# A change to a kernel

A Trainium2 kernel in raw Bass. Each change is traced through the code before it is run; then its result is given, and at the end why.

## The inputs

From the reference program:

~~~python
kernel_name = 'mk_gnn_ffn_d2_gnn_r8_e70db1'
~~~

The reference program's inputs, by name, type and shape:

~~~text
x: float32 [6250, 256]
src: int32 [206250]
dst: int32 [206250]
edge_type_500: int32 [206250]
L0_gnn_W1: float32 [256, 256]
L0_gnn_W2: float32 [256, 256]
L0_gnn_b: float32 [256]
L0_ffn_weight: float32 [256, 256]
L0_ffn_bias: float32 [256]
L1_gnn_relation_emb: float32 [500, 256]
L1_gnn_msg_w: float32 [4, 64, 64]
L1_gnn_msg_b: float32 [4, 64]
L1_gnn_upd_w: float32 [4, 64, 64]
L1_gnn_upd_b: float32 [4, 64]
L1_gnn_gate_w: float32 [1, 256]
L1_gnn_gate_b: float32 [1]
L1_ffn_attention_mask: float32 [8, 1, 1, 512]
L1_ffn_wr: float32 [256, 1]
L1_ffn_br: float32 [1]
L1_ffn_w1: float32 [256, 1024]
L1_ffn_b1: float32 [1024]
L1_ffn_w2: float32 [1024, 256]
L1_ffn_b2: float32 [256]
~~~

## The kernel

This version passes the check below. Parts that the changes do not touch are left out, as marked.

~~~python
import concourse.bass as bass
from concourse import mybir
from contextlib import ExitStack
F32 = mybir.dt.float32
BF16 = mybir.dt.bfloat16
F16 = mybir.dt.float16
I32 = mybir.dt.int32
ALU = mybir.AluOpType
ACT = mybir.ActivationFunctionType
AX = mybir.AxisListType.X
P = 128
N = 6250
D = 256
E = 206250
R = 500
H = 1024
NB = -(-N // P)
TAIL = N - (NB - 1) * P
TILES = -(-E // P)
SC = -(-(TILES + NB) // P)
SLOTS = SC * P
FULLC = E // (P * P)
RESTT = (E - FULLC * P * P) // P
RESTE = E - FULLC * P * P - RESTT * P
W = 260
DW = D + 1
PAD_SRC = NB * P - 1
PAD_DST = 1 << 13
HT = H // P
FI = NB // 2 + 1
RING = 16
LEAD = 2
RK = 4
RP = R // RK
REL = RING // 2
HALF = REL // 2
IT = SLOTS // RING
HG = 16
TOP = N // 2 - 1
BITS = 31
EPS = 1e-5
SK = 4
U = 7
G = 8
class Chain:
    def __init__(self, eng, sem):
        self.eng, self.sem, self.base, self.n = eng, sem, 0, 0
    def __call__(self, ins):
        self.n += 1
        ins.then_inc(self.sem, 1)
        self.eng.wait_ge(self.sem, self.base + self.n)
    def issue(self, ins):
        self.n += 1
        ins.then_inc(self.sem, 1)
        return self.base + self.n
    def need(self, mark):
        self.eng.wait_ge(self.sem, mark)
    def enter(self, step, per):
        self.start, self.per = (self.base, self.n), per
        self.base, self.n = self.start[0] + self.start[1] + step * per, 0
    def leave(self, steps):
        assert self.n == self.per, (self.n, self.per)
        self.base, self.n = self.start[0] + self.start[1] + steps * self.per, 0
def program(nc, x, src, dst, etype, w1_0, w2_0, b_0, wf, bf, rel, msg_w, msg_b, upd_w, upd_b,
            gate_w, gate_b, wr, br, w1, b1, w2, b2, out):
    ctx = ExitStack()
    with ctx:
        def sb(name, shape, dt=F32):
            return ctx.enter_context(nc.sbuf_tensor(name, shape, dt))
        def sem(name):
            return ctx.enter_context(nc.semaphore(name))
        edges_d = nc.dram_tensor("edges_d", (SLOTS, 3 * P), I32).ap()
        t1_d = nc.dram_tensor("t1_d", (NB * P, W), F32).ap()
        t2_d = nc.dram_tensor("t2_d", (NB * P, W), F32).ap()
        types_d = nc.dram_tensor("types_d", (SLOTS, P), F16).ap()
        rel_d = nc.dram_tensor("rel_d", (2 * IT, P, HALF * DW), F32).ap()
        relw_d = nc.dram_tensor("relw_d", (R, DW), F32).ap()
        acc_d = nc.dram_tensor("acc_d", (NB * P, W), F32).ap()
        X = sb("X", [P, NB, D])
        accf = sb("accf", [P, NB * W])
        work = sb("work", [P, RING * W + REL * DW + RING * P // 2 + RK * REL * P // 2])
        srci = sb("srci", [P, SLOTS + RING], I32)
        dstf = sb("dstf", [P, SLOTS])
        brow = sb("brow", [1, SLOTS], I32)
        idxs = sb("idxs", [P, RING], I32)
        sel = sb("sel", [P, 4, P])
        acc = accf[:, :].rearrange("p (b w) -> p b w", w=W)
        gath = work[:, 0:RING * W].rearrange("p (k w) -> p k w", w=W)
# ... lines 89 to 112 left out
        hlo = srci[:, :].bitcast(BF16)[:, 0:SLOTS]
        hhi = srci[:, :].bitcast(BF16)[:, SLOTS:2 * SLOTS]
        lo_i = slot_f[:, :, 0:P].bitcast(I32)
        hi_i = dstf[:, :].bitcast(I32).rearrange("p (c e) -> p c e", e=P)
        o = 2 * H
        f1 = work[:, 0:o].rearrange("p (t n) -> p t n", t=2)
        f2 = work[:, o:o + HT * D].rearrange("p (t n) -> p t n", t=HT)
        o += HT * D
        hid = work[:, o:o + 2 * HT * 2 * P].rearrange("p (r t n) -> p r t n", r=2, t=HT)
        relb = sb("relb", [P, 3, RK, DW + 1], BF16)
        tid = sb("tid", [P, RK])
        gw = sb("gw", [P, D])
        gprod = sb("gprod", [P, 2, D])
        gb = sb("gb", [P, 1])
        glog = sb("glog", [P, RK])
        ident = sb("ident", [P, P])
        ones = sb("ones", [P, P])
        iof = sb("iof", [P, P])
        iob = sb("iob", [P, P], BF16)
        zb = sb("zb", [P, P], BF16)
        pidx = sb("pidx", [P, SC])
# ... lines 134 to 141 left out
        zts = sb("zts", [P, 2, 2 * D])
# ... lines 143 to 146 left out
        sm0 = sb("sm0", [P, NB])
        sm1 = sb("sm1", [P, NB])
# ... lines 149 to 175 left out
        b1s = sb("b1s", [P, HT])
        b2s = sb("b2s", [P, D])
        tri = sb("tri", [P, P])
        valid = sb("valid", [P, NB])
        score = sb("score", [P, NB])
        keyed = sb("keyed", [P, NB])
        flag = sb("flag", [P, NB])
        tie = sb("tie", [P, NB])
        pick = sb("pick", [P, NB])
        shift = sb("shift", [P, BITS], I32)
        bit = sb("bit", [P, BITS], I32)
        bitf = sb("bitf", [P, BITS])
        found = sb("found", [P, 1], I32)
        trial = sb("trial", [P, 1], I32)
        step = sb("step", [P, 1], I32)
        hits = sb("hits", [P, 1])
        sign = sb("sign", [P, 1])
        want = sb("want", [P, 1])
        thr = sb("thr", [P, 1])
        need = sb("need", [P, 1])
        def bank(name):
            return ctx.enter_context(nc.psum_tensor(name, [P, 512], F32))
        psE = ctx.enter_context(nc.psum_tensor("psE", [P, 4, 512], F32))
        psT = ctx.enter_context(nc.psum_tensor("psT", [P, 2, 512], F32))
        psY = ctx.enter_context(nc.psum_tensor("psY", [P, 2, 512], F32))
# ... lines 201 to 258 left out
        s_hits = sem("s_hits")
        s_total = sem("s_total")
        s_fz = sem("s_fz")
        s_ftp = sem("s_ftp")
        s_fts = sem("s_fts")
        s_hp = sem("s_hp")
        s_hs = sem("s_hs")
        s_fy = sem("s_fy")
        s_fc = sem("s_fc")
        s_fo = sem("s_fo")
        s_out = sem("s_out")
        s_prv = sem("s_prv")
        s_relw = sem("s_relw")
        s_relwd = sem("s_relwd")
        s_uzero = sem("s_uzero")
        s_uacc = sem("s_uacc")
        s_uload = [sem(f"s_uload{k}") for k in range(SK)]
        s_urows = [sem(f"s_urows{k}") for k in range(SK)]
        s_uold = [sem(f"s_uold{k}") for k in range(SK)]
        s_uput = [sem(f"s_uput{k}") for k in range(SK)]
# ... lines 279 to 288 left out
        def _(sp):
# ... lines 290 to 300 left out
            sp.dma_start(X[:, 0:NB - 1, :], x[0:(NB - 1) * P, :].rearrange("(b p) d -> p b d", p=P)).then_inc(s_x, 16)
            sp.dma_start(X[0:TAIL, NB - 1, :], x[(NB - 1) * P:N, :]).then_inc(s_x, 16)
            sp.wait_ge(s_raw, 16 * 9)
            sp.dma_start(src_t, raw[:, :, :]).then_inc(s_ed, 16)
            sp.dma_start(prv[1:P, :].bitcast(I32), raw[0:P - 1, :, 2 * P - 1],
                         allow_slow_non_contiguous=True).then_inc(s_prv, 16)
            sp.dma_start(prv[0:1, 1:SC].bitcast(I32), raw[P - 1:P, 0:SC - 1, 2 * P - 1],
                         allow_slow_non_contiguous=True).then_inc(s_prv, 16)
            sp.dma_start(w1s[:, :, :], w1_0.rearrange("(t p) n -> p t n", p=P)).then_inc(s_w, 16)
            sp.dma_start(w2s[:, :, :], w2_0.rearrange("(t p) n -> p t n", p=P)).then_inc(s_w, 16)
# ... lines 311 to 316 left out
            for t, a in ((b0s, b_0), (bfs, bf)):
                sp.dma_start(t[:, :], a.rearrange("(o d) -> o d", o=1).broadcast_to([P, D])).then_inc(s_w, 16)
            sp.dma_start(b2s[:, :], b2.rearrange("(o d) -> o d", o=1).broadcast_to([P, D])).then_inc(s_w, 16)
            sp.dma_start(wrs[:, :], wr.rearrange("d o -> o d").broadcast_to([P, D])).then_inc(s_w, 16)
            sp.dma_start(brs[:, :], br.rearrange("(o d) -> o d", o=1).broadcast_to([P, 1])).then_inc(s_w, 16)
            sp.dma_start(b1s[:, :], b1.rearrange("(t p) -> p t", p=P), allow_slow_non_contiguous=True).then_inc(s_w, 16)
            for t, a in ((mbs, msg_b), (ubs, upd_b)):
# ... lines 324 to 333 left out
            def table(layer, dram):
                for c in range(NB // 7):
                    sp.wait_ge(s_trow, layer * NB + 7 * (c + 1))
                    sp.dma_start(dram.rearrange("(b p) w -> p b w", p=P)[:, 7 * c:7 * c + 7, :],
                                 acc[:, 7 * c:7 * c + 7, :]).then_inc(s_td, 16)
            def load_types(p, i, h):
                sp.wait_ge(s_oht, p * 2 * IT + 2 * i + h + 1)
                sp.dma_start(types_w[0:RP, h, :], types_d[bass.ds(RING * i + REL * h, REL), :].rearrange(
                    "(o s) e -> o (s e)", o=1).broadcast_to([RP, REL * P])).then_inc(s_tb[h], 16)
            def store_rows(i, h):
                sp.wait_ge(s_relc, 4 + REL * i + HALF * h + HALF)
                sp.dma_start(rel_d[bass.ds(2 * i + h, 1), :, :].rearrange("o p w -> (o p) w"),
                             relg[:, h, :, :].rearrange("p k w -> p (k w)")).then_inc(s_rst[h], 16)
            def stored(i, h):
                sp.wait_ge(s_rst[h], 16 * i + 16)
                sp.sem_inc(s_rfree, 1)
            def load_rows(i, h):
                sp.wait_ge(s_prod, RING * i + REL * h)
                sp.dma_start(relg[:, h, :, :].rearrange("p k w -> p (k w)"),
                             rel_d[bass.ds(2 * i + h, 1), :, :].rearrange("o p w -> (o p) w")).then_inc(s_rl[h], 16)
            def unordered(layer):
                sp.load(any_drop, unsorted[0:1, 0:1])
                with sp.If_ne(any_drop, 0):
                    sp.wait_ge(s_uzero, layer + 1)
                    sp.dma_start(acc_d.rearrange("(b p) w -> p b w", p=P), acc[:, :, :]).then_inc(s_uacc, 16)
                    sp.wait_ge(s_uacc, 32 * layer + 16)
                    with sp.Fori(0, SLOTS // SK) as i:
                        for k in range(SK):
                            t = SK * i + k
                            edge = edges_d[bass.ds(t, 1), :]
                            sp.dma_start(u_edge, edge.rearrange("o (n e) -> (o e) n", e=P),
                                         allow_slow_non_contiguous=True).then_inc(s_uload[k], 16)
                            sp.dma_start(u_dst, edge[:, P:2 * P].broadcast_to([P, P])).then_inc(s_uload[k], 16)
                            sp.wait_ge(s_uput[k], 16 * (layer * (SLOTS // SK) + i) + 16)
                            sp.sem_inc(s_utile, 1)
                    sp.dma_start(acc[:, :, :], acc_d.rearrange("(b p) w -> p b w", p=P)).then_inc(s_uacc, 16)
                    sp.wait_ge(s_uacc, 32 * layer + 32)
            any_drop = sp.alloc_register("any_drop_sp")
# ... lines 372 to 400 left out
                load_types(1, i + 1, 0)
                load_rows(i + 1, 0)
                load_types(1, i + 1, 1)
                load_rows(i + 1, 1)
            unordered(1)
            sp.wait_ge(s_add, 2 * SLOTS + 4)
            sp.wait_ge(s_oht, 2 * 2 * IT + 2)
            sp.dma_start(f1, w1.rearrange("(t p) n -> p t n", p=P)).then_inc(s_fw, 16)
            sp.dma_start(f2, w2.rearrange("(t p) n -> p t n", p=P)).then_inc(s_fw, 16)
            for c in range(NB // 7):
                sp.wait_ge(s_fo, 2 + 7 * (c + 1))
                b0, full = 7 * c, min(7 * c + 7, NB - 1)
                sp.dma_start(out[b0 * P:full * P, :].rearrange("(b p) d -> p b d", p=P), acc[:, b0:full, 0:D]).then_inc(s_out, 16)
            sp.dma_start(out[(NB - 1) * P:N, :], acc[0:TAIL, NB - 1, 0:D]).then_inc(s_out, 16)
            sp.wait_ge(s_out, 16 * (NB // 7 + 1))
        @block.gpsimd
        def _(pool):
            pool.memset(ident[:, :], 0.0).then_inc(s_pool, 1)
            pool.memset(ones[:, :], 1.0).then_inc(s_const, 1)
            pool.iota(iof[:, :], [[1, P]], base=0, channel_multiplier=0, allow_small_or_imprecise_dtypes=True).then_inc(s_const, 1)
            pool.iota(iob[:, :], [[1, P]], base=0, channel_multiplier=0, allow_small_or_imprecise_dtypes=True).then_inc(s_const, 1)
            pool.iota(pidx[:, :], [[P, SC]], base=0, channel_multiplier=1, allow_small_or_imprecise_dtypes=True).then_inc(s_const, 1)
            pool.memset(zb[:, :], 0.0).then_inc(s_const, 1)
            pool.memset(tri[:, :], 1.0).then_inc(s_pool, 1)
            pool.iota(valid[:, :], [[P, NB]], base=0, channel_multiplier=1, allow_small_or_imprecise_dtypes=True).then_inc(s_const, 1)
            pool.iota(shift[:, :], [[-1, BITS]], base=BITS - 1, channel_multiplier=0).then_inc(s_const, 1)
            pool.iota(tid[:, :], [[RP, RK]], base=0, channel_multiplier=1, allow_small_or_imprecise_dtypes=True).then_inc(s_const, 1)
            pool.wait_ge(s_pool, 2)
            pool.affine_select(out=tri[:, :], in_=tri[:, :], compare_op=ALU.is_gt, fill=0.0, base=0,
# ... lines 430 to 434 left out
            for c in range(SC):
                pool.indirect_dma_start(slot_i[:, c, :], None, edges_d,
                                        bass.IndirectOffsetOnAxis(ap=tpi[:, c:c + 1], axis=0)).then_inc(s_slot, 16)
            pool.wait_ge(s_cvf, SC)
            pool.tensor_tensor(slot_f[:, :, 2 * P:3 * P], slot_f[:, :, 2 * P:3 * P],
                               bp128[:, :].unsqueeze(2).broadcast_to([P, SC, P]), ALU.subtract).then_inc(s_cv, 1)
            pool.wait_ge(s_hl, 1)
            with pool.Fori(0, SLOTS // HG // 2) as i:
                for r in range(2):
                    n = 2 * i + r
                    pool.wait_ge(s_ohh, n + 1)
                    pool.tensor_tensor(dist[:, r, :, :], hhi[:, bass.ds(HG * n, HG)].unsqueeze(2).broadcast_to([P, HG, NB]),
                                       iob[:, 0:NB].unsqueeze(1).broadcast_to([P, HG, NB]), ALU.subtract).then_inc(s_dist, 1)
            def gathers(i, layer, table):
                first = layer * SLOTS
                for k in range(RING):
                    if k % 8 == 0:
                        pool.wait_ge(s_idx, layer * (2 * IT + 2) + k // 8 + 1 + 2 * i)
                    pool.wait_ge(s_mm, first + k + 1 + RING * i)
                    pool.sem_inc(s_turn, 1)
                    pool.wait_ge(s_td, 16 * (NB // 7) * (1 + layer))
                    pool.indirect_dma_start(gath[:, k, :], None, table, bass.IndirectOffsetOnAxis(
                        ap=idxs[:, k:k + 1], axis=0)).then_inc(s_g[k], 16)
            any_drop = pool.alloc_register("any_drop_pool")
            def unordered(layer, table):
                pool.load(any_drop, unsorted[0:1, 0:1])
                with pool.If_ne(any_drop, 0):
                    with pool.Fori(0, SLOTS // SK) as i:
                        for k in range(SK):
                            n = layer * (SLOTS // SK) + i
                            pool.wait_ge(s_uload[k], 32 * n + 32)
                            pool.sem_inc(s_turn, 1)
                            pool.wait_ge(s_td, 16 * (NB // 7) * (1 + layer))
                            pool.indirect_dma_start(u_rows, None, table, bass.IndirectOffsetOnAxis(
                                ap=u_edge[:, 0:1], axis=0)).then_inc(s_urows[k], 16)
                            if layer == 1:
                                pool.wait_ge(s_relwd, 16)
                                pool.indirect_dma_start(u_rel[:, 0:DW], None, relw_d, bass.IndirectOffsetOnAxis(
                                    ap=u_edge[:, 2:3], axis=0)).then_inc(s_urows[k], 16)
                            pool.wait_ge(s_uto, layer * SLOTS + SK * i + k + 1)
                            pool.sem_inc(s_turn, 1)
                            pool.wait_ge(s_uacc, 32 * layer + 16)
                            pool.indirect_dma_start(u_old, None, acc_d, bass.IndirectOffsetOnAxis(
                                ap=u_edge[:, 1:2], axis=0)).then_inc(s_uold[k], 16)
                            pool.wait_ge(s_uadd, layer * SLOTS + SK * i + k + 1)
                            pool.sem_inc(s_turn, 1)
                            pool.wait_ge(s_uacc, 32 * layer + 16)
                            pool.indirect_dma_start(acc_d, bass.IndirectOffsetOnAxis(ap=u_edge[:, 1:2], axis=0),
                                                    u_old, None).then_inc(s_uput[k], 16)
            with pool.Fori(0, IT) as i:
                gathers(i, 0, t1_d)
            unordered(0, t1_d)
            with pool.Fori(0, IT) as i:
                gathers(i, 1, t2_d)
            unordered(1, t2_d)
        @block.tensor
        def _(pe):
            pe.sem_inc(s_hmm, 2)
            pe.sem_inc(s_st, 2)
            pe.sem_inc(s_mm, RING)
            pe.sem_inc(s_rel, REL)
            pe.sem_inc(s_ztp, 2)
            pe.sem_inc(s_y, 2)
            pe.sem_inc(s_ftp, 2)
            pe.sem_inc(s_fy, 2)
# ... lines 500 to 507 left out
            pe.wait_ge(s_cnt, 1)
            nc.tensor.matmul(psY[:, 1, 0:NB + 1], ones[:, :], cnt[:, :], start=True, stop=True).then_inc(s_lo, 1)
            pe.wait_ge(s_tp, 1)
            nc.tensor.transpose(psE[0:SC, 3, 0:P], bp[:, :], ident[:, :]).then_inc(s_bt, 1)
            nc.tensor.matmul(psY[:, 0, 0:NB], zb[:, :], zb[:, 0:NB], start=True, stop=False)
            with pe.Fori(0, SLOTS // HG // 2) as i:
                for r in range(2):
# ... lines 515 to 519 left out
                    ins.then_inc(s_hmm, 1)
            nc.tensor.matmul(psY[:, 0, 0:NB], zb[:, :], zb[:, 0:NB], start=False, stop=True).then_inc(s_hist, 1)
            pe.wait_ge(s_cv, 1)
            for c in range(SC):
# ... lines 524 to 565 left out
            def unordered(layer):
                pe.load(any_drop, unsorted[0:1, 0:1])
                with pe.If_ne(any_drop, 0):
                    with pe.Fori(0, SLOTS // SK) as i:
                        for k in range(SK):
                            n = layer * SLOTS + SK * i + k
                            pe.wait_ge(s_usel, n + 1)
                            if layer == 0:
                                pe.wait_ge(s_urows[k], 16 * i + 16)
                            else:
                                pe.wait_ge(s_uprod, SK * i + k + 1)
                            nc.tensor.matmul(psE[:, 0, 0:DW], sel[:, 0, :], u_rows[:, 0:DW],
                                             start=True, stop=True).then_inc(s_umm, 1)
            def dense(stage, nk, weights):
                first = stage * NB
                def turn(n, par, gap=1):
                    pe.wait_ge(s_z, n + 3)
                    pe.wait_ge(s_zts, n + gap)
                    for t in range(nk):
                        ins = nc.tensor.transpose(psT[:, par, t * P:t * P + P], zst[:, par, t * P:t * P + P], ident[:, :])
                    ins.then_inc(s_ztp, 1)
                def product(n, par, gap=1):
                    pe.wait_ge(s_zts, n + 3)
                    pe.wait_ge(s_yo, n + gap)
                    for t in range(nk):
                        ins = nc.tensor.matmul(psY[:, par, 0:D], zts[:, par, t * P:t * P + P], weights(t),
                                               start=(t == 0), stop=(t == nk - 1))
                    ins.then_inc(s_y, 1)
# ... lines 594 to 613 left out
            pe.wait_ge(s_zts, 2 * NB + 2)
            pe.wait_ge(s_yo, 2 * NB + 2)
            edge_pass(1)
            unordered(1)
            dense(2, 2, lambda t: wt[:, 1, t, :])
            dense(3, 2, lambda t: wt[:, 2, t, :])
            with pe.Fori(0, BITS + 2) as i:
                pe.wait_ge(s_hits, i + 1)
                nc.tensor.matmul(psE[:, 0, 0:1], ones[:, :], hits[:, :], start=True, stop=True).then_inc(s_total, 1)
            pe.wait_ge(s_hits, BITS + 3)
            nc.tensor.matmul(psE[:, 1, 0:NB], tri[:, :], tie[:, :], start=True, stop=True)
            nc.tensor.matmul(psE[:, 2, 0:NB], ones[:, :], tie[:, :], start=True, stop=True).then_inc(s_total, 1)
            def turn(m, par, blocks=2):
                pe.wait_ge(s_fz, m + 3)
                pe.wait_ge(s_fts, m + 1)
                for t in range(2):
                    for q in range(blocks):
                        ins = nc.tensor.transpose(psT[:, par, (2 * t + q) * P:(2 * t + q) * P + P],
                                                  zst[:, par, q * D + t * P:q * D + t * P + P], ident[:, :])
                ins.then_inc(s_ftp, 1)
            def feed(m, par, blocks=2):
                w = blocks * P
                pe.wait_ge(s_fts, m + 3)
                for ht in range(HT):
                    pe.wait_ge(s_hs, HT * m + ht + 1)
                    for t in range(2):
                        ins = nc.tensor.matmul(psE[:, ht % 4, 0:w], f1[:, t, ht * P:ht * P + P],
                                               zts[:, par, 2 * t * P:2 * t * P + w], start=(t == 0), stop=(t == 1))
                    ins.then_inc(s_hp, 1)
                for q in range(blocks):
                    pe.wait_ge(s_fc, 2 * m + q + 1)
                    for ht in range(HT):
                        pe.wait_ge(s_hs, HT * m + ht + 5)
                        ins = nc.tensor.matmul(psY[:, q, 0:D], hid[:, par, ht, q * P:q * P + P], f2[:, ht, :],
                                               start=(ht == 0), stop=(ht == HT - 1))
                    ins.then_inc(s_fy, 1)
            pe.wait_ge(s_fw, 32)
            turn(0, 0)
# ... lines 652 to 656 left out
            turn(FI - 2, 1)
            feed(FI - 3, 0)
            turn(FI - 1, 0, 1)
            feed(FI - 2, 1)
            feed(FI - 1, 0, 1)
        @block.scalar
        def _(act):
            act.sem_inc(s_sc, 2)
            act.sem_inc(s_zts, 2)
            act.sem_inc(s_fts, 2)
            act.sem_inc(s_hs, 4)
            act.sem_inc(s_relc, 4)
            act.sem_inc(s_ohh, 2)
            act.wait_ge(s_const, 10)
            act.wait_ge(s_sq, 1)
            nc.scalar.activation(glog[0:RP, :], glog[0:RP, :], ACT.Sigmoid, bias=gb[0:RP, :]).then_inc(s_sqd, 1)
            act.wait_ge(s_slot, 16 * SC)
            act.wait_ge(s_hl, 1)
            for c in range(SC):
                nc.scalar.copy(slot_f[:, c, P:3 * P], slot_i[:, c, 0:2 * P]).then_inc(s_cvf, 1)
            nc.scalar.copy(types_h, slot_i[:, :, 2 * P:3 * P]).then_inc(s_typ, 1)
            with act.Fori(0, SLOTS // HG // 2) as i:
                for r in range(2):
# ... lines 680 to 688 left out
            for c in range(SC):
                act.wait_ge(s_st, c + 3)
                nc.scalar.copy(srci[:, bass.ts(c, P)], psT[:, c % 2, 0:P])
                nc.scalar.copy(dstf[:, bass.ts(c, P)], psT[:, c % 2, P:2 * P]).then_inc(s_sc, 1)
            act.wait_ge(s_sq, 2)
            nc.scalar.activation(degu[:, :], degu[:, :], ACT.Sqrt).then_inc(s_sqd, 1)
            act.wait_ge(s_sq, 3)
            nc.scalar.activation(rstd[:, :], rstd[:, :], ACT.Sqrt).then_inc(s_sqd, 1)
            def edge_pass(layer):
                def indices(i, h):
                    act.wait_ge(s_mm, layer * SLOTS + 8 * h + 8 + RING * i)
                    nc.scalar.copy(idxs[:, 8 * h:8 * h + 8], srci[:, bass.ds(RING * i + 8 * h, 8)]).then_inc(s_idx, 1)
                indices(0, 0)
                indices(0, 1)
                with act.Fori(0, IT) as i:
                    for h in range(2):
                        if layer == 0:
                            act.wait_ge(s_rfree, 2 * i + h + 1)
                            for j in range(HALF):
                                m = REL * i + HALF * h + j
                                act.wait_ge(s_rel, REL + m + 1)
                                nc.scalar.copy(relg[:, h, j, :], psR[j][:, 0:DW]).then_inc(s_relc, 1)
                        indices(i + 1, h)
            def dense(stage, nk):
                def copy(n, par, gap=1):
                    act.wait_ge(s_ztp, n + 3)
                    act.wait_ge(s_y, n + gap)
                    nc.scalar.copy(zts[:, par, 0:nk * P], psT[:, par, 0:nk * P]).then_inc(s_zts, 1)
                copy(stage * NB, 0, gap=2)
                with act.Fori(0, (NB - 1) // G) as i:
                    for k in range(G):
                        copy(stage * NB + 1 + G * i + k, (k + 1) % 2)
# ... lines 721 to 730 left out
            act.wait_ge(s_sq, 7)
            nc.scalar.activation(rstd[:, :], rstd[:, :], ACT.Sqrt).then_inc(s_sqd, 1)
            edge_pass(1)
            dense(2, 2)
            dense(3, 2)
            act.wait_ge(s_sq, 8)
            nc.scalar.activation(rstd[:, :], rstd[:, :], ACT.Sqrt).then_inc(s_sqd, 1)
            def feed(m, par, blocks=2):
                w = blocks * P
                act.wait_ge(s_ftp, m + 3)
                act.wait_ge(s_fy, 2 * m + 1)
                nc.scalar.copy(zts[:, par, :].rearrange("p (t n) -> p t n", t=2)[:, :, 0:w],
                               psT[:, par, :].rearrange("p (t n) -> p t n", t=2)[:, :, 0:w]).then_inc(s_fts, 1)
                for ht in range(HT):
                    act.wait_ge(s_hp, HT * m + ht + 1)
                    nc.scalar.activation(hid[:, par, ht, 0:w], psE[:, ht % 4, 0:w], ACT.Gelu_apprx_tanh,
                                         bias=b1s[:, ht:ht + 1]).then_inc(s_hs, 1)
            with act.Fori(0, FI // 2) as i:
                feed(2 * i, 0)
                feed(2 * i + 1, 1)
            feed(FI - 1, 0, 1)
        @block.vector
        def _(dve):
# ... lines 754 to 757 left out
            def root(t, ahead):
                roots[0] += 1
                ahead.then_inc(s_sq, 1)
                dve.wait_ge(s_sqd, roots[0] + 1)
                link(v.reciprocal(t, t))
            dve.sem_inc(s_add, 4)
            dve.sem_inc(s_z, 2)
            dve.sem_inc(s_yo, 2)
            dve.sem_inc(s_fz, 2)
            dve.sem_inc(s_fo, 2)
            dve.sem_inc(s_fc, 2)
            dve.sem_inc(s_oht, 2)
            dve.sem_inc(s_prod, 8)
            v.memset(X[:, NB - 1, :], 0.0)
            v.memset(raw[:, FULLC, 0:P], PAD_SRC)
            v.memset(raw[:, FULLC, P:2 * P], PAD_DST)
            v.memset(raw[:, FULLC, 2 * P:3 * P], 0).then_inc(s_pad, 1)
            dve.wait_ge(s_w, 16 * (3 + 32 + 8))
            for m in (1, 2):
# ... lines 777 to 795 left out
            link(ins)
            v.memset(prv[0:1, 0:1].bitcast(I32), 0).then_inc(s_relw, 1)
            for part in range(3):
                link(v.tensor_copy(relb[0:q, part, :, 0:DW], rel_sb[0:q, :, :]))
# ... lines 800 to 803 left out
            dve.wait_ge(s_wt, 1)
            v.tensor_copy(wt[:, :, :, :].rearrange("p m t i -> p m (t i)"), psE[:, 0:3, :]).then_inc(s_wc, 1)
            def moments():
                link(v.tensor_tensor(sm0[:, :], st[:, :, 1], st[:, :, 4], ALU.add))
                link(v.tensor_scalar(mean[:, :], sm0[:, :], 0.5, None, ALU.mult))
                link(v.tensor_tensor(sm0[:, :], st[:, :, 1], st[:, :, 4], ALU.subtract))
                link(v.tensor_tensor(sm0[:, :], sm0[:, :], sm0[:, :], ALU.mult))
                link(v.tensor_tensor(sm1[:, :], st[:, :, 2], st[:, :, 5], ALU.add))
                link(v.tensor_scalar(sm1[:, :], sm1[:, :], 1.0 / D, EPS, ALU.mult, ALU.add))
                root(rstd[:, :], v.scalar_tensor_tensor(rstd[:, :], sm0[:, :], 0.25, sm1[:, :], ALU.mult, ALU.add))
            def normed(out, b):
                return v.tensor_scalar(out, X[:, b, :], mean[:, bass.ds(b, 1)], rstd[:, bass.ds(b, 1)],
                                       ALU.subtract, ALU.mult)
# ... lines 817 to 875 left out
                def one_hots(i, h):
                    dve.wait_ge(s_tb[h], 16 * (layer * IT + i + 1))
                    dve.wait_ge(s_rel, layer * REL * IT + REL * i + HALF * h + HALF)
                    for t in range(RK):
                        ins = v.tensor_scalar(oht[0:RP, h, t, :, :], types[0:RP, h, layer, :, :], tid[0:RP, t:t + 1],
                                              None, ALU.is_equal)
                    ins.then_inc(s_oht, 1)
# ... lines 883 to 920 left out
            def unordered(layer):
                dve.load(any_drop, unsorted[0:1, 0:1])
                with dve.If_ne(any_drop, 0):
                    v.memset(accf[:, :], 0.0).then_inc(s_uzero, 1)
                    with dve.Fori(0, SLOTS // SK) as i:
                        for k in range(SK):
                            n = layer * SLOTS + SK * i + k
                            dve.wait_ge(s_uload[k], 32 * (layer * (SLOTS // SK) + i) + 32)
                            v.tensor_copy(u_dstf, u_dst)
                            v.tensor_copy(u_own, u_edge[:, 1:2]).then_inc(s_uown, 1)
                            dve.wait_ge(s_uown, n + 1)
                            v.tensor_scalar(u_edge[:, 1:2], u_edge[:, 1:2], PAD_SRC, None, ALU.min).then_inc(s_uto, 1)
                            v.tensor_scalar(sel[:, 0, :], u_dstf, u_own, None, ALU.is_equal).then_inc(s_usel, 1)
                            if layer == 1:
                                dve.wait_ge(s_urows[k], 16 * (SLOTS // SK) + 32 * i + 32)
                                v.tensor_tensor(u_rows[:, 0:DW], u_rows[:, 0:DW], u_rel[:, 0:DW],
                                                ALU.mult).then_inc(s_uprod, 1)
                            dve.wait_ge(s_uold[k], 16 * (layer * (SLOTS // SK) + i) + 16)
                            dve.wait_ge(s_umm, n + 1)
                            v.tensor_tensor(u_old[:, 0:DW], u_old[:, 0:DW], psE[:, 0, 0:DW], ALU.add).then_inc(s_uadd, 1)
                    dve.wait_ge(s_uacc, 32 * layer + 32)
# ... lines 942 to 961 left out
            def freed(stage, j):
                dve.wait_ge(s_ztp, stage * NB + j + 1)
            def product(stage, j):
                dve.wait_ge(s_y, stage * NB + j + 3)
            def taken(stage, j):
                dve.wait_ge(s_yo, stage * NB + j + 3)
            def settle():
                link(v.memset(glog[:, 0:1], 0.0))
            def rows0(j, r):
                deg_j = degu[:, bass.ds(j, 1)]
                v.scalar_tensor_tensor(zst[:, r, 0:D], acc[:, j, 0:D], deg_j, tmp[:, r, :], ALU.mult, ALU.add)
                v.scalar_tensor_tensor(zst[:, r, D:2 * D], acc[:, j, 0:D], deg_j, tmp[:, r, :],
                                       ALU.mult, ALU.mult).then_inc(s_z, 1)
            def squares(j):
                v.scalar_tensor_tensor(sqj[:, :], acc[:, j, 0:D], 1.0, acc[:, j, 0:D], ALU.mult, ALU.mult,
                                       accum_out=ssq[:, bass.ds(j, 1)])
# ... lines 978 to 1014 left out
            def rows1(j, r):
                normed(zst[:, r, 0:D], j).then_inc(s_z, 1)
            def moments_of(j):
                v.bn_stats(st[:, j, :], X[:, j, :])
            def step1(j, r, first=False, left=G):
                if left > 1:
                    freed(1, j + 2)
                    rows1(j + 2, r)
                product(1, j)
                v.tensor_tensor(gprod[:, r, :], psY[:, r, 0:D], bfs[:, :], ALU.add).then_inc(s_yo, 1)
                taken(1, j)
                v.tensor_tensor(X[:, j, :], X[:, j, :], gprod[:, r, :], ALU.add)
                if not first:
                    moments_of(j - 1)
# ... lines 1029 to 1035 left out
            with dve.Fori(0, NB // U) as i:
                for k in range(U):
                    b = U * i + k
                    v.tensor_scalar(acc[:, b, 0:D], X[:, b, :], mean[:, bass.ds(b, 1)], rdeg[:, bass.ds(b, 1)],
                                    ALU.subtract, ALU.mult).then_inc(s_trow, 1)
            dve.wait_ge(s_td, 2 * 16 * (NB // 7))
            v.memset(accf[:, :], 0.0).then_inc(s_zero, 1)
            dve.wait_ge(s_zero, 2)
            edge_pass(1)
            dve.wait_ge(s_add, 2 * SLOTS + 4)
            unordered(1)
            def rows2(j, r):
                v.tensor_copy(zst[:, r, 0:D], acc[:, j, 0:D]).then_inc(s_z, 1)
            def step2(j, r, first=False, left=G):
                if left > 1:
                    freed(2, j + 2)
                    rows2(j + 2, r)
                normed(tmp[:, r, :], j)
                product(2, j)
                v.scalar_tensor_tensor(gprod[:, r, :], mbs[:, :], acc[:, j, D:DW], psY[:, r, 0:D],
                                       ALU.mult, ALU.add).then_inc(s_yo, 1)
                taken(2, j)
                v.scalar_tensor_tensor(acc[:, j, 0:D], gprod[:, r, :], inq[:, bass.ds(j, 1)], tmp[:, r, :],
                                       ALU.mult, ALU.add)
            sweep(2, rows2, step2)
            settle()
            def step3(j, r, first=False, left=G):
                if left > 1:
                    freed(3, j + 2)
                    rows2(j + 2, r)
                product(3, j)
                v.tensor_tensor(gprod[:, r, :], psY[:, r, 0:D], ubs[:, :], ALU.add).then_inc(s_yo, 1)
                taken(3, j)
                xj = X[:, j, :].rearrange("p (c a) -> p c a", a=4)
                v.tensor_tensor(xj, xj, gprod[:, r, :].rearrange("p (a c) -> p c a", a=4), ALU.add)
                if not first:
                    moments_of(j - 1)
# ... lines 1073 to 1080 left out
                    ins = normed(acc[:, U * i + k, 0:D], U * i + k)
                link(ins)
                for k in range(U):
                    v.scalar_tensor_tensor((junk if k < 4 else junk2)[:, k % 4, :], acc[:, U * i + k, 0:D], 1.0, wrs[:, :],
                                           ALU.mult, ALU.mult, accum_out=score[:, bass.ds(U * i + k, 1)])
                link.leave(NB // U)
            settle()
            link(v.tensor_scalar(valid[:, :], valid[:, :], float(N), None, ALU.is_lt))
            link(v.tensor_scalar(score[:, :], score[:, :], brs[:, :], None, ALU.add))
            v.memset(trial[:, :], 1)
            v.memset(found[:, :], 0)
            link(v.memset(thr[:, :], 0.0))
            link(v.tensor_tensor(bit[:, :], trial[:, :].broadcast_to([P, BITS]), shift[:, :], ALU.logical_shift_left))
            link(v.tensor_copy(bitf[:, :], bit[:, :]))
            v.scalar_tensor_tensor(flag[:, :], score[:, :], thr[:, :], valid[:, :], ALU.is_ge, ALU.mult,
                                   accum_out=hits[:, :]).then_inc(s_hits, 1)
            dve.wait_ge(s_total, 1)
            link(v.tensor_scalar(need[:, :], psE[:, 0, 0:1], float(TOP), None, ALU.is_ge))
            v.tensor_scalar(sign[:, :], need[:, :], 2.0, -1.0, ALU.mult, ALU.add)
            link(v.tensor_scalar(want[:, :], need[:, :], float(2 * TOP - N - 1), float(N - TOP + 1), ALU.mult, ALU.add))
            link(v.tensor_scalar(keyed[:, :], score[:, :], sign[:, :], None, ALU.mult))
            with dve.Fori(0, BITS) as i:
                link.enter(i, 3)
                link(v.tensor_tensor(trial[:, :], found[:, :], bit[:, bass.ds(i, 1)], ALU.bitwise_or))
                v.scalar_tensor_tensor(flag[:, :], keyed[:, :], trial[:, :].bitcast(F32), valid[:, :], ALU.is_ge, ALU.mult,
                                       accum_out=hits[:, :]).then_inc(s_hits, 1)
                dve.wait_ge(s_total, i + 2)
                link(v.scalar_tensor_tensor(step[:, :], psE[:, 0, 0:1], want[:, :], bitf[:, bass.ds(i, 1)],
                                            ALU.is_ge, ALU.mult))
# ... lines 1110 to 1112 left out
            v.scalar_tensor_tensor(pick[:, :], score[:, :], thr[:, :], valid[:, :], ALU.is_gt, ALU.mult,
                                   accum_out=hits[:, :]).then_inc(s_hits, 1)
            dve.wait_ge(s_total, BITS + 2)
            v.tensor_scalar(need[:, :], psE[:, 0, 0:1], -1.0, float(TOP), ALU.mult, ALU.add)
            v.scalar_tensor_tensor(tie[:, :], score[:, :], thr[:, :], valid[:, :], ALU.is_equal, ALU.mult).then_inc(s_hits, 1)
            dve.wait_ge(s_total, BITS + 3)
            link(v.tensor_copy(sm0[:, :], psE[:, 2, 0:NB]))
            link(v.tensor_tensor_scan(sm1[:, :], ones[:, 0:NB], sm0[:, :], 0.0, ALU.mult, ALU.add))
            link(v.tensor_tensor(sm1[:, :], sm1[:, :], sm0[:, :], ALU.subtract))
            link(v.tensor_tensor(sm1[:, :], sm1[:, :], psE[:, 1, 0:NB], ALU.add))
            link(v.scalar_tensor_tensor(sm1[:, :], sm1[:, :], need[:, :], tie[:, :], ALU.is_lt, ALU.mult))
            link(v.tensor_tensor(pick[:, :], pick[:, :], sm1[:, :], ALU.add))
            link(v.tensor_tensor(pick[:, :], pick[:, :], score[:, :], ALU.mult))
            def rows(m, r, blocks=2):
                dve.wait_ge(s_ftp, m + 1)
                v.tensor_copy(zst[:, r, 0:blocks * D].rearrange("p (q d) -> p q d", d=D),
                              acc[:, bass.ds(2 * m, blocks), 0:D]).then_inc(s_fz, 1)
            def finish(m, blocks=2):
                for q in range(blocks):
                    dve.wait_ge(s_fy, 2 * m + q + 3)
                    v.tensor_tensor(gprod[:, q, :], psY[:, q, 0:D], b2s[:, :], ALU.add).then_inc(s_fc, 1)
                dve.wait_ge(s_fc, 2 * m + blocks + 2)
                for q in range(blocks):
                    b = 2 * m + q
                    ins = v.scalar_tensor_tensor(gprod[:, q, :], gprod[:, q, :], pick[:, bass.ds(b, 1)], X[:, b, :],
                                                 ALU.mult, ALU.add)
                link(ins)
                for q in range(blocks):
                    b = 2 * m + q
                    v.tensor_tensor(acc[:, b, 0:D], gprod[:, q, :], acc[:, b, 0:D], ALU.add).then_inc(s_fo, 1)
                dve.wait_ge(s_fo, 2 * m + blocks + 2)
            rows(0, 0)
            with dve.Fori(0, FI // 2 - 1) as i:
                link.enter(i, 2)
                rows(2 * i + 1, 1)
                finish(2 * i)
                rows(2 * i + 2, 0)
                finish(2 * i + 1)
                link.leave(FI // 2 - 1)
            rows(FI - 2, 1)
            finish(FI - 3)
            rows(FI - 1, 0, 1)
            finish(FI - 2)
            finish(FI - 1, 1)
_INS = ['x', 'src', 'dst', 'edge_type_500', 'L0_gnn_W1', 'L0_gnn_W2', 'L0_gnn_b', 'L0_ffn_weight', 'L0_ffn_bias',
        'L1_gnn_relation_emb', 'L1_gnn_msg_w', 'L1_gnn_msg_b', 'L1_gnn_upd_w', 'L1_gnn_upd_b', 'L1_gnn_gate_w',
        'L1_gnn_gate_b', 'L1_ffn_wr', 'L1_ffn_br', 'L1_ffn_w1', 'L1_ffn_b1', 'L1_ffn_w2', 'L1_ffn_b2']
def kernel(**inputs):
    import numpy as _np
    import concourse.bacc as _bacc
    from concourse.bass_utils import run_bass_kernel_spmd as _run
    nc = _bacc.Bacc("TRN2", target_bir_lowering=False, num_devices=1)
    arrays, args = {}, []
    for name in _INS:
        a = _np.ascontiguousarray(inputs[name])
        arrays[f"in_{name}"] = a
        args.append(nc.dram_tensor(f"in_{name}", a.shape, mybir.dt.from_np(a.dtype), kind="ExternalInput").ap())
    args.append(nc.dram_tensor("out_0", (N, D), F32, kind="ExternalOutput").ap())
# ... lines 1171 to 1174 left out
~~~

## The check

Each version is built for the chip and then run in the instruction-level simulator with its race detector on. The run must end, and the outputs must be finite and agree with the reference within bounds. A version can fail by a data race, a semaphore race, a deadlock, NaN or inf, wrong values, a read of memory that it has not written, or a refusal by the build. The simulator fills memory that was never written with NaN and refuses most reads of bytes that still belong to an earlier tile.

## Change 1, to the kernel above

~~~diff
--- before.py
+++ after.py
@@ -27,7 +27,6 @@
 PAD_SRC = NB * P - 1
 PAD_DST = 1 << 13
 HT = H // P
-FI = NB // 2 + 1
 RING = 16
 LEAD = 2
 RK = 4
@@ -37,6 +36,10 @@
 IT = SLOTS // RING
 HG = 16
 TOP = N // 2 - 1
+CB = -(-TOP // P)
+CTAIL = TOP - (CB - 1) * P
+FI = CB // 2 + 1
+OUT_OF_REACH = 1 << 13
 BITS = 31
 EPS = 1e-5
 SK = 4
@@ -76,6 +79,7 @@
         rel_d = nc.dram_tensor("rel_d", (2 * IT, P, HALF * DW), F32).ap()
         relw_d = nc.dram_tensor("relw_d", (R, DW), F32).ap()
         acc_d = nc.dram_tensor("acc_d", (NB * P, W), F32).ap()
+        h_d = nc.dram_tensor("h_d", (NB * P, W), F32).ap()
         X = sb("X", [P, NB, D])
         accf = sb("accf", [P, NB * W])
         work = sb("work", [P, RING * W + REL * DW + RING * P // 2 + RK * REL * P // 2])
@@ -119,6 +123,14 @@
         f2 = work[:, o:o + HT * D].rearrange("p (t n) -> p t n", t=HT)
         o += HT * D
         hid = work[:, o:o + 2 * HT * 2 * P].rearrange("p (r t n) -> p r t n", r=2, t=HT)
+        o = 2 * H + HT * D
+        place_lo = work[:, o:o + NB * P // 2].bitcast(BF16).rearrange("p (b l) -> p b l", l=P)
+        o += NB * P // 2
+        place_w = work[:, o:o + NB * CB].bitcast(BF16).rearrange("p (b q h) -> p b q h", q=2, h=CB)
+        o += NB * CB
+        place_hi = work[:, o:o + NB * CB // 2 + 1].bitcast(BF16)[:, 0:NB * CB].rearrange("p (b h) -> p b h", h=CB)
+        hg = accf[:, 0:CB * W].rearrange("p (c w) -> p c w", w=W)
+        base = X[:, 0:CB, :]
         relb = sb("relb", [P, 3, RK, DW + 1], BF16)
         tid = sb("tid", [P, RK])
         gw = sb("gw", [P, D])
@@ -182,6 +194,10 @@
         flag = sb("flag", [P, NB])
         tie = sb("tie", [P, NB])
         pick = sb("pick", [P, NB])
+        place = sb("place", [P, NB], I32)
+        part_i = sb("part_i", [P, 2, NB], I32)
+        part_b = sb("part_b", [P, 2, NB], BF16)
+        picked = sb("picked", [P, CB], I32)
         shift = sb("shift", [P, BITS], I32)
         bit = sb("bit", [P, BITS], I32)
         bitf = sb("bitf", [P, BITS])
@@ -266,6 +282,15 @@
         s_fy = sem("s_fy")
         s_fc = sem("s_fc")
         s_fo = sem("s_fo")
+        s_hrow = sem("s_hrow")
+        s_hd = sem("s_hd")
+        s_xh = sem("s_xh")
+        s_place = sem("s_place")
+        s_list = sem("s_list")
+        s_picked = sem("s_picked")
+        s_h = [sem(f"s_h{k}") for k in range(4)]
+        s_base = [sem(f"s_base{k}") for k in range(4)]
+        s_put = sem("s_put")
         s_out = sem("s_out")
         s_prv = sem("s_prv")
         s_relw = sem("s_relw")
@@ -407,12 +432,15 @@
             sp.wait_ge(s_oht, 2 * 2 * IT + 2)
             sp.dma_start(f1, w1.rearrange("(t p) n -> p t n", p=P)).then_inc(s_fw, 16)
             sp.dma_start(f2, w2.rearrange("(t p) n -> p t n", p=P)).then_inc(s_fw, 16)
+            sp.wait_ge(s_hrow, 1)
+            sp.dma_start(h_d.rearrange("(b p) w -> p b w", p=P), acc[:, :, :]).then_inc(s_hd, 16)
             for c in range(NB // 7):
-                sp.wait_ge(s_fo, 2 + 7 * (c + 1))
+                sp.wait_ge(s_xh, c + 1)
                 b0, full = 7 * c, min(7 * c + 7, NB - 1)
-                sp.dma_start(out[b0 * P:full * P, :].rearrange("(b p) d -> p b d", p=P), acc[:, b0:full, 0:D]).then_inc(s_out, 16)
-            sp.dma_start(out[(NB - 1) * P:N, :], acc[0:TAIL, NB - 1, 0:D]).then_inc(s_out, 16)
+                sp.dma_start(out[b0 * P:full * P, :].rearrange("(b p) d -> p b d", p=P), X[:, b0:full, :]).then_inc(s_out, 16)
+            sp.dma_start(out[(NB - 1) * P:N, :], X[0:TAIL, NB - 1, :]).then_inc(s_out, 16)
             sp.wait_ge(s_out, 16 * (NB // 7 + 1))
+            sp.wait_ge(s_put, 16 * CB)
         @block.gpsimd
         def _(pool):
             pool.memset(ident[:, :], 0.0).then_inc(s_pool, 1)
@@ -487,6 +515,27 @@
             with pool.Fori(0, IT) as i:
                 gathers(i, 1, t2_d)
             unordered(1, t2_d)
+            pool.wait_ge(s_hrow, 1)
+            for c in range(NB // 7):
+                pool.tensor_tensor(X[:, 7 * c:7 * c + 7, :], X[:, 7 * c:7 * c + 7, :], acc[:, 7 * c:7 * c + 7, 0:D],
+                                   ALU.add).then_inc(s_xh, 1)
+            pool.wait_ge(s_xh, NB // 7)
+            pool.wait_ge(s_picked, 1)
+            pool.wait_ge(s_hd, 16)
+            for c in range(CB):
+                pool.indirect_dma_start(hg[:, c, :], None, h_d, bass.IndirectOffsetOnAxis(
+                    ap=picked[:, c:c + 1], axis=0)).then_inc(s_h[c % 4], 16)
+            pool.wait_ge(s_out, 16 * (NB // 7 + 1))
+            for c in range(CB):
+                pool.indirect_dma_start(base[:, c, :], None, out, bass.IndirectOffsetOnAxis(
+                    ap=picked[:, c:c + 1], axis=0)).then_inc(s_base[c % 4], 16)
+            for k in range(4):
+                pool.wait_ge(s_base[k], 16 * -(-(CB - k) // 4))
+            for c in range(CB):
+                rows = P if c < CB - 1 else CTAIL
+                pool.wait_ge(s_fo, c + 3)
+                pool.indirect_dma_start(out, bass.IndirectOffsetOnAxis(ap=picked[0:rows, c:c + 1], axis=0),
+                                        base[0:rows, c, :], None).then_inc(s_put, 16)
         @block.tensor
         def _(pe):
             pe.sem_inc(s_hmm, 2)
@@ -620,9 +669,16 @@
             with pe.Fori(0, BITS + 2) as i:
                 pe.wait_ge(s_hits, i + 1)
                 nc.tensor.matmul(psE[:, 0, 0:1], ones[:, :], hits[:, :], start=True, stop=True).then_inc(s_total, 1)
-            pe.wait_ge(s_hits, BITS + 3)
-            nc.tensor.matmul(psE[:, 1, 0:NB], tri[:, :], tie[:, :], start=True, stop=True)
-            nc.tensor.matmul(psE[:, 2, 0:NB], ones[:, :], tie[:, :], start=True, stop=True).then_inc(s_total, 1)
+            for n, marks in enumerate((tie, pick)):
+                pe.wait_ge(s_hits, BITS + 3 + n)
+                nc.tensor.matmul(psE[:, 1, 0:NB], tri[:, :], marks[:, :], start=True, stop=True)
+                nc.tensor.matmul(psE[:, 2, 0:NB], ones[:, :], marks[:, :], start=True, stop=True).then_inc(s_total, 1)
+            pe.wait_ge(s_place, 1)
+            for b in range(NB):
+                ins = nc.tensor.matmul(psE[:, 3, 0:2 * CB], place_lo[:, b, :],
+                                       place_w[:, b, :, :].rearrange("p q h -> p (q h)"),
+                                       start=(b == 0), stop=(b == NB - 1))
+            ins.then_inc(s_list, 1)
             def turn(m, par, blocks=2):
                 pe.wait_ge(s_fz, m + 3)
                 pe.wait_ge(s_fts, m + 1)
@@ -663,7 +719,6 @@
         def _(act):
             act.sem_inc(s_sc, 2)
             act.sem_inc(s_zts, 2)
-            act.sem_inc(s_fts, 2)
             act.sem_inc(s_hs, 4)
             act.sem_inc(s_relc, 4)
             act.sem_inc(s_ohh, 2)
@@ -737,10 +792,6 @@
             nc.scalar.activation(rstd[:, :], rstd[:, :], ACT.Sqrt).then_inc(s_sqd, 1)
             def feed(m, par, blocks=2):
                 w = blocks * P
-                act.wait_ge(s_ftp, m + 3)
-                act.wait_ge(s_fy, 2 * m + 1)
-                nc.scalar.copy(zts[:, par, :].rearrange("p (t n) -> p t n", t=2)[:, :, 0:w],
-                               psT[:, par, :].rearrange("p (t n) -> p t n", t=2)[:, :, 0:w]).then_inc(s_fts, 1)
                 for ht in range(HT):
                     act.wait_ge(s_hp, HT * m + ht + 1)
                     nc.scalar.activation(hid[:, par, ht, 0:w], psE[:, ht % 4, 0:w], ACT.Gelu_apprx_tanh,
@@ -764,6 +815,7 @@
             dve.sem_inc(s_z, 2)
             dve.sem_inc(s_yo, 2)
             dve.sem_inc(s_fz, 2)
+            dve.sem_inc(s_fts, 2)
             dve.sem_inc(s_fo, 2)
             dve.sem_inc(s_fc, 2)
             dve.sem_inc(s_oht, 2)
@@ -1087,6 +1139,7 @@
             settle()
             link(v.tensor_scalar(valid[:, :], valid[:, :], float(N), None, ALU.is_lt))
             link(v.tensor_scalar(score[:, :], score[:, :], brs[:, :], None, ALU.add))
+            v.tensor_copy(acc[:, :, D], score[:, :]).then_inc(s_hrow, 1)
             v.memset(trial[:, :], 1)
             v.memset(found[:, :], 0)
             link(v.memset(thr[:, :], 0.0))
@@ -1121,39 +1174,64 @@
             link(v.tensor_tensor(sm1[:, :], sm1[:, :], sm0[:, :], ALU.subtract))
             link(v.tensor_tensor(sm1[:, :], sm1[:, :], psE[:, 1, 0:NB], ALU.add))
             link(v.scalar_tensor_tensor(sm1[:, :], sm1[:, :], need[:, :], tie[:, :], ALU.is_lt, ALU.mult))
-            link(v.tensor_tensor(pick[:, :], pick[:, :], sm1[:, :], ALU.add))
-            link(v.tensor_tensor(pick[:, :], pick[:, :], score[:, :], ALU.mult))
-            def rows(m, r, blocks=2):
+            v.tensor_tensor(pick[:, :], pick[:, :], sm1[:, :], ALU.add).then_inc(s_hits, 1)
+            dve.wait_ge(s_total, BITS + 4)
+            link(v.tensor_copy(sm0[:, :], psE[:, 2, 0:NB]))
+            link(v.tensor_tensor_scan(sm1[:, :], ones[:, 0:NB], sm0[:, :], 0.0, ALU.mult, ALU.add))
+            link(v.tensor_tensor(sm1[:, :], sm1[:, :], sm0[:, :], ALU.subtract))
+            link(v.tensor_tensor(sm1[:, :], sm1[:, :], psE[:, 1, 0:NB], ALU.add))
+            link(v.scalar_tensor_tensor(sm1[:, :], pick[:, :], float(-OUT_OF_REACH), sm1[:, :], ALU.mult, ALU.add))
+            link(v.tensor_scalar(place[:, :], sm1[:, :], float(OUT_OF_REACH), None, ALU.add))
+            v.tensor_scalar(part_i[:, 0, :], place[:, :], P - 1, None, ALU.bitwise_and)
+            link(v.tensor_scalar(part_i[:, 1, :], place[:, :], 7, None, ALU.logical_shift_right))
+            link(v.tensor_copy(part_b[:, :, :], part_i[:, :, :]))
+            link(v.tensor_tensor(place_hi, part_b[:, 1, :].unsqueeze(2).broadcast_to([P, NB, CB]),
+                                 iob[:, 0:CB].unsqueeze(1).broadcast_to([P, NB, CB]), ALU.is_equal))
+            v.tensor_scalar(place_w[:, :, 0, :], place_hi, pidx[:, 0:1], None, ALU.mult)
+            v.tensor_tensor(place_w[:, :, 1, :], place_hi, iob[:, 0:NB].unsqueeze(2).broadcast_to([P, NB, CB]), ALU.mult)
+            v.tensor_tensor(place_lo, part_b[:, 0, :].unsqueeze(2).broadcast_to([P, NB, P]),
+                            iob[:, :].unsqueeze(1).broadcast_to([P, NB, P]), ALU.is_equal).then_inc(s_place, 1)
+            dve.wait_ge(s_list, 1)
+            link(v.tensor_scalar(sm0[:, 0:CB], psE[:, 3, CB:2 * CB], float(P), None, ALU.mult))
+            v.tensor_tensor(picked[:, :], sm0[:, 0:CB], psE[:, 3, 0:CB], ALU.add).then_inc(s_picked, 1)
+            def rows(m, r, i, blocks=2):
+                for q in range(blocks):
+                    dve.wait_ge(s_h[2 * r + q], 16 * i + 16)
                 dve.wait_ge(s_ftp, m + 1)
                 v.tensor_copy(zst[:, r, 0:blocks * D].rearrange("p (q d) -> p q d", d=D),
-                              acc[:, bass.ds(2 * m, blocks), 0:D]).then_inc(s_fz, 1)
-            def finish(m, blocks=2):
+                              hg[:, bass.ds(2 * m, blocks), 0:D]).then_inc(s_fz, 1)
+            def turned(m, r, blocks=2):
+                dve.wait_ge(s_ftp, m + 3)
+                dve.wait_ge(s_fy, 2 * m + 1)
+                w = blocks * P
+                v.tensor_copy(zts[:, r, :].rearrange("p (t n) -> p t n", t=2)[:, :, 0:w],
+                              psT[:, r, :].rearrange("p (t n) -> p t n", t=2)[:, :, 0:w]).then_inc(s_fts, 1)
+            def finish(m, r, i, blocks=2):
                 for q in range(blocks):
+                    dve.wait_ge(s_base[2 * r + q], 16 * i + 16)
                     dve.wait_ge(s_fy, 2 * m + q + 3)
                     v.tensor_tensor(gprod[:, q, :], psY[:, q, 0:D], b2s[:, :], ALU.add).then_inc(s_fc, 1)
-                dve.wait_ge(s_fc, 2 * m + blocks + 2)
-                for q in range(blocks):
-                    b = 2 * m + q
-                    ins = v.scalar_tensor_tensor(gprod[:, q, :], gprod[:, q, :], pick[:, bass.ds(b, 1)], X[:, b, :],
-                                                 ALU.mult, ALU.add)
-                link(ins)
-                for q in range(blocks):
-                    b = 2 * m + q
-                    v.tensor_tensor(acc[:, b, 0:D], gprod[:, q, :], acc[:, b, 0:D], ALU.add).then_inc(s_fo, 1)
+                    c = 2 * m + q
+                    dve.wait_ge(s_fc, c + 3)
+                    v.scalar_tensor_tensor(base[:, c, :], gprod[:, q, :], hg[:, c, D:DW], base[:, c, :],
+                                           ALU.mult, ALU.add).then_inc(s_fo, 1)
                 dve.wait_ge(s_fo, 2 * m + blocks + 2)
-            rows(0, 0)
+            rows(0, 0, 0)
+            turned(0, 0)
+            rows(1, 1, 0)
             with dve.Fori(0, FI // 2 - 1) as i:
-                link.enter(i, 2)
-                rows(2 * i + 1, 1)
-                finish(2 * i)
-                rows(2 * i + 2, 0)
-                finish(2 * i + 1)
-                link.leave(FI // 2 - 1)
-            rows(FI - 2, 1)
-            finish(FI - 3)
-            rows(FI - 1, 0, 1)
-            finish(FI - 2)
-            finish(FI - 1, 1)
+                turned(2 * i + 1, 1)
+                rows(2 * i + 2, 0, i + 1)
+                finish(2 * i, 0, i)
+                turned(2 * i + 2, 0)
+                rows(2 * i + 3, 1, i + 1)
+                finish(2 * i + 1, 1, i)
+            turned(FI - 2, 1)
+            rows(FI - 1, 0, FI // 2, 1)
+            finish(FI - 3, 0, FI // 2 - 1)
+            turned(FI - 1, 0, 1)
+            finish(FI - 2, 1, FI // 2 - 1)
+            finish(FI - 1, 0, FI // 2, 1)
 _INS = ['x', 'src', 'dst', 'edge_type_500', 'L0_gnn_W1', 'L0_gnn_W2', 'L0_gnn_b', 'L0_ffn_weight', 'L0_ffn_bias',
         'L1_gnn_relation_emb', 'L1_gnn_msg_w', 'L1_gnn_msg_b', 'L1_gnn_upd_w', 'L1_gnn_upd_b', 'L1_gnn_gate_w',
         'L1_gnn_gate_b', 'L1_ffn_wr', 'L1_ffn_br', 'L1_ffn_w1', 'L1_ffn_b1', 'L1_ffn_w2', 'L1_ffn_b2']
~~~

### Trace

1. Hunks, in order.
   - Constants: CB=25, CTAIL=52, FI=13, OUT_OF_REACH=8192.
   - DRAM h_d; work views place_lo, place_w, place_hi; hg over accf; base over X.
   - Small tiles place, part_i, part_b, picked; 15 semaphores.
   - SP stores acc to h_d, then X to out.
   - Pool adds acc into X, gathers hg and base, scatters to out.
   - PE counts for tie and pick, then a list matmul into psE bank 3.
   - ACT loses the psT to zts copy; DVE takes it over, with the seed of s_fts.
   - DVE writes score into acc column D, builds picked, and runs rows/turned/finish over 25 blocks.

2. Sizes. N=6250 gives NB=49 and TOP=3124; 24*128=3072 leaves 52. FI=13 means pairs 0..11 and one single block, 25 in all. Is work large enough? It holds 4160+2056+1024+2048=9288 floats. place_lo takes 4096..7232, place_w (1225 floats) ends at 8457, and place_hi (613) ends at 9070. f1 and f2 end at 4096. All fits. The small tiles add under 1 KiB per partition.

3. Does hid, at 4096..8192, overwrite the place views too early? ACT writes hid only after `act.wait_ge(s_hp, HT * m + ht + 1)`, raised by PE matmuls that follow the list matmuls. MATMULs complete in program order by the Trainium skill's TensorE page, so those reads are over.

4. Selection counts. s_hits: first 1, the loop brings 32, pick 33, tie 34, new pick sum 35. PE waits BITS+3=34 and then 35. s_total: 33 from the loop, then 34 and 35; DVE waits 34 and 35. The second write of psE banks 1 and 2 follows s_hits 35, issued after DVE's linked reads of those banks. Ordered.

5. Values. place is the exclusive count, plus 8192 where pick is 0. A picked node gets 0..3123; an unpicked one has high part at least 64, outside 0..24. All bf16 factors are integers up to 127, hence exact. `picked` becomes 128*b+p. Lanes 52..127 of block 24 get 0, which is a legal gather row, and the scatter takes only 52 rows. valid keeps picked nodes below 6250. DVE dependencies place, part_i, part_b, place_hi each pass a link before use. The result x+h, plus score*(y+b2) on picked rows, equals the old formula.

6. Are h_d bytes all written? acc columns 257..259 come from `v.memset(accf[:, :], 0.0)` before edge_pass(1), and column D from the new copy, which raises s_hrow. The DMA covers all 49*128 rows. Closed.

7. Reuse of accf as hg: Pool waits s_xh 7 (its own reads of acc) and s_hd 16 (the DMA's read), and s_hrow orders DVE's reads. Reuse of X as base: Pool waits s_out 128, the total of 7+1 stores. The base gathers read out after every store has landed. Scatters follow totals on s_base: 112, 96, 96, 96 for 7, 6, 6, 6 gathers. Scattered rows are distinct, because each place holds one node.

8. The removed ACT waits were s_ftp and s_fy. zts is now protected in turned by `dve.wait_ge(s_fy, 2 * m + 1)`, past feed(m-2). ACT's hid overwrite still follows feed(m-2), since PE reaches feed(m)'s s_hp after it. psT is protected by s_fts m+1 in turn, seeded with 2 on DVE.

9. Deadlock question. DVE: rows 0, turned 0, rows 1, turned 1 (s_fy 3, from feed 0, which needs s_fts 3 and seeded s_fc). rows 2 needs s_ftp 3. finish 0 needs s_fy 3 and 4. turned 2 needs s_fy 5, i.e. feed 1 q=0, which needs s_fc 3 from finish 0. Middle, i=2: turned 5, rows 6, finish 4, turned 6, rows 7, finish 5, by the same shape. End: turned 12 needs s_fy 25 from feed 11, whose s_fc 23 is given by finish 10 (24). finish 12 needs s_fy 27, from feed 12 with s_fc 25 after finish 11 q=0. No cycle. The middle lines of PE's FFN loop are not printed; the printed ends agree with this order.

10. psE bank 3: DVE reads it for picked, and feed(0) writes it after s_fts 3. turned(0) follows rows(0), which waits for a gather that itself waited for s_picked. No bank conflict.

11. Completion of the gathers. Pool issues
   `pool.indirect_dma_start(hg[:, c, :] ... ).then_inc(s_h[c % 4], 16)`
   for c=0..24 with no wait inside the loop. s_h[0] therefore collects c=0,4,8,12,16,20,24, all possibly in flight. DVE's `dve.wait_ge(s_h[2 * r + q], 16 * i + 16)` asks for 16 at i=0, 32 at i=1, and so on. Does anything hold the gather of c=4 until DVE has seen 16? Pool's next waits are s_out and the s_base totals, neither of which depends on rows. SP and the stores do not either. So nothing does.

12. Can other increments meet the threshold? The Trainium skill's DMA page says each DMA's 16 comes from up to 16 independently finishing engines, and that two DMAs in flight on one semaphore can let an intermediate wait pass before the earlier has landed. Some engines' shares of c=4 can fill in for missing shares of c=0. DVE would then read hg[:,0,:] partly unlanded. Only the last threshold, 112 on s_h[0], is the full total.

13. The same holds for s_base: seven gathers on s_base[0], with finish(0) waiting for 16. Could Pool's later waits for all s_base totals help DVE? They hold only the scatters; on s_base[0], DVE's finish(0) waits just for 16. The s_out wait separates h gathers from base gathers, not gathers in one group. By contrast gathers() in the edge pass keeps one outstanding gather per s_g[k] through s_mm, and other printed multi-DMA waits ask for totals. s_put is waited only at 400, a total, and is sound.

14. Weighing. Layout, values, counts and slot reuse close. The open item is intermediate waits on s_h and s_base while several gathers share each semaphore. It is first met at rows(0), as a wait different increments can meet, with a data race on hg as its consequence. The forecast is a semaphore race report. The remaining doubt is whether the detector credits order to gathers of a single Pool queue; the skill's account gives no such order.

Verdict before the run: it fails with a semaphore race (chance of passing: 33 in 100).

### Result

The version failed with a semaphore race.

~~~text
SemaphoreRace: DVE (I-8176) waits for semaphore $191 s_h0 >= 16, which can be met by Pool (I-1083) (incremented it to 16) and also by Pool (I-1119) (incremented it to 64): on hardware the wait may pass after either.
~~~

## Trying a fix

Steps 11 to 13 found it: the message's I-1083, reaching 16, and I-1119, reaching 64, are unordered gathers sharing s_h0, and DVE's wait is for 16. Before each gather, Pool must await the semaphore's previous total; s_base needs the same.

~~~diff
--- before.py
+++ after.py
@@ -524,8 +524,12 @@
             pool.wait_ge(s_hd, 16)
             for c in range(CB):
+                if c >= 4:
+                    pool.wait_ge(s_h[c % 4], 16 * (c // 4))
                 pool.indirect_dma_start(hg[:, c, :], None, h_d, bass.IndirectOffsetOnAxis(
                     ap=picked[:, c:c + 1], axis=0)).then_inc(s_h[c % 4], 16)
             pool.wait_ge(s_out, 16 * (NB // 7 + 1))
             for c in range(CB):
+                if c >= 4:
+                    pool.wait_ge(s_base[c % 4], 16 * (c // 4))
                 pool.indirect_dma_start(base[:, c, :], None, out, bass.IndirectOffsetOnAxis(
                     ap=picked[:, c:c + 1], axis=0)).then_inc(s_base[c % 4], 16)
~~~

Gather c now starts only after gather c-4 has raised their shared semaphore to 16 * (c // 4), so each later increment is ordered after those that DVE's wait counted. Pool waits only on its own gathers, so no cycle arises, and the totals 112 and 96 stay. The remaining risk is a hidden fault, most plausibly the 25 scatters into out, which do not wait for one another; their rows are distinct, so a pass is likelier. Chance of passing: 80 in 100.

The patched version passed the check.

The run confirms the two added waits together, in the simulator; the patched version was not run on a chip. The patch cures the fault: each increment that a DVE wait does not count now comes after those it counts. It gives up overlap, since at most four gathers into `hg`, and at most four into `base`, are in flight. No run tested the `s_base` wait alone, and the message does not name `s_base`.

## Why change 1 failed

The deciding rule is the Trainium skill's DMA page: the 16 is counted by engines that finish independently, so a later DMA's early completions can fill an earlier one's count. Before the change `rows` copied from `acc`, which DVE itself had written, so no DMA stood between. A chip could be harmed: DVE could copy rows of `hg` that have not landed. No chip run shows it.

The trace in hindsight. The forecast was right. Steps 11 and 12 decided it and hold: they set the unguarded loop against the threshold of 16. Step 14 names `rows(0)` as first met, which fits the message. Step 13 rests partly on left-out lines of `edge_pass` when it says that `gathers()` keeps one gather outstanding through `s_mm`. Its second site, `s_base`, is guarded in the patched version. The result settles step 14's doubt: for the detector, sharing a Pool queue does not order the increment to 64 after the one to 16. The passing run also settles, for the simulator, what step 9 left open about PE's unprinted middle lines.

To carry over. When several DMAs share a semaphore and a consumer waits there for less than their total, check that each DMA which the wait does not count is issued only after the DMAs that it counts have completed, or only after the wait itself has passed.
